# A change to a kernel

A Trainium2 kernel in raw Bass. Each change is traced through the code before it is run; then its result is given, and at the end why.

## The inputs

The reference program's inputs, by name, type and shape:

~~~text
x: float32 [16, 128, 256]
fside_S2_0: float32 [128]
ctx_2048: float32 [16, 128, 256]
g_xattn: float32 [2]
g_ffn: float32 [2]
L0_xattn_k: float32 [16, 256]
L0_ffn_Wr: float32 [256, 8]
L0_ffn_Wg: float32 [8, 256, 176]
L0_ffn_Wu: float32 [8, 256, 176]
L0_ffn_Wd: float32 [8, 176, 256]
L0_ffn_Sg: float32 [256, 704]
L0_ffn_Su: float32 [256, 704]
L0_ffn_Sd: float32 [704, 256]
L0_ffn_Wsg: float32 [256, 1]
L1_ffn_gate_w: float32 [8, 256]
L1_ffn_w_up: float32 [704, 256]
L1_ffn_w_gate: float32 [704, 256]
L1_ffn_w_down: float32 [256, 704]
L1_ffn_up_A: float32 [8, 16, 256]
L1_ffn_up_B: float32 [8, 704, 16]
L1_ffn_gate_A: float32 [8, 16, 256]
L1_ffn_gate_B: float32 [8, 704, 16]
L1_ffn_down_A: float32 [8, 16, 704]
L1_ffn_down_B: float32 [8, 256, 16]
~~~

## The kernel

This version passes the check below. Parts that the changes do not touch are left out, as marked.

~~~python
from contextlib import ExitStack
import concourse.bass as bass
from concourse import mybir
F32 = mybir.dt.float32
F32R = mybir.dt.float32r
BF16 = mybir.dt.bfloat16
I32 = mybir.dt.int32
ALU = mybir.AluOpType
ACT = mybir.ActivationFunctionType
AX_X = mybir.AxisListType.X
P = 128
B = 16
D = 256
DT = D // P
G = 4
BG = B // G
NT = BG * P
NH0, I0 = 16, 8
HALF, QUARTER = I0 // 2, I0 // 4
E = 8
RANK = 16
F0, FS = 176, 704
EJ = E * F0 // P
SJ = -(-FS // P)
TAIL = FS - (SJ - 1) * P
J0 = EJ + SJ
W0T = 4 * P + D
W1T = 4 * P + 2 * P + D + P
W1X = 4 * P + D
W1N = W1X + SJ * W1T
W1K = 8
W1C = W1N // W1K
NR = E + 2
HEADS, HD = 16, 16
HH = P // HD
VA = HD + 1
OS = 32
EPS = 1e-5
MASKED = -10000.0
# ... lines 40 to 45 stand in the diff
TURN_AT = (4, 5, 6, 7)
PHASES = 4
class Count:
    def __init__(self, sem):
        self.sem, self.base, self.n = sem, 0, 0
    def mark(self, ins):
        ins.then_inc(self.sem, 1)
        self.n += 1
    def value(self):
        return self.base + self.n
    def enter(self, g, per, start):
        self.base, self.n = g * per + start, 0
    def leave(self, per, rounds, start):
        assert self.n == per, (self.n, per)
        self.base, self.n = start + per * rounds, 0
def flamingo_kernel(nc, x, ctx_nat, ctx_half, ctx_t, ctx_one, filt, bias, gates, w0, wr, w1, gw, ramp_in, out):
    es = ExitStack()
    with es:
        sb = lambda name, shape, dt=F32: es.enter_context(nc.sbuf_tensor(name, shape, dt))
        sem = lambda name: es.enter_context(nc.semaphore(name))
        bank = [es.enter_context(nc.psum_tensor(f"bank{i}", [P, 1024], F32)) for i in range(4)]
        X = sb("X", [P, B, D])
        ident = sb("ident", [P, P])
        identb = sb("identb", [P, P], BF16)
        ones_blk = sb("ones_blk", [P, NH0, I0])
        neg = sb("neg", [P, 4, P], BF16)
        bias_c = sb("bias_c", [P, 1])
        gate_in = sb("gate_in", [P, 4])
        gate = sb("gate", [P, 4])
        ramp = sb("ramp", [P, E])
# ... lines 76 to 85 left out
        A1 = sb("A1", [P, 17792])
# ... lines 87 to 93 left out
        (toep, ctxN, ctxT, vN, vT, kv_, zr_, z4, stg_) = carve(
            A1, [NH0 * 2 * P, BG * D, BG * D, BG * D, BG * D, 1024, 1024, 8 * HALF * P, 2 * W0T])
        toep = toep.rearrange("p (h c) -> p h c", h=NH0)
# ... lines 97 to 115 left out
        xn, xT = (A1[:, at:at + BG * D] for at in (NH0 * 2 * P, NH0 * 2 * P + 2 * BG * D))
        xn = xn.rearrange("p (b d) -> p b d", b=BG)
        spread = A1[:, NH0 * 2 * P:NH0 * 2 * P + 2 * NT].rearrange("p (r b t) -> p r b t", r=2, b=BG)
# ... lines 119 to 139 left out
        (cst_, cmv_) = carve(A1[:, 16448 + W1C:], [B * 6, B * 2])
        cst, cmv = (v.rearrange("p (b s) -> p b s", b=B) for v in (cst_, cmv_))
        (cvar, ctmp, crs, cnb) = carve(A1[:, 16448 + W1C + D:], [B] * 4)
# ... lines 143 to 150 left out
        dMD = R1[:, 2 * W1N + 18 * NT:2 * W1N + 19 * NT]
        d_tmp = A1[:, 22 * NT:26 * NT]
        dxn = d_tmp.rearrange("p (u b d) -> p u b d", u=2, b=BG)
        dhot = d_tmp.bitcast(BF16).rearrange("p (r b t) -> p r b t", r=2, b=B)
        dsilu, dscaled, dc1, dc2 = (v.rearrange("p (u t) -> p u t", u=2) for v in (dsilu_, dscaled_, dc1_, dc2_))
        (dst_, dmv_, dvar, dtmp, drs, dnb) = carve(dM2_, [B * 6, B * 2, B, B, B, B])
        (dlg_, deq_, dl2_, do1_, do2_, drk, dtop, dctok, cT_) = carve(
            A1[:, 31 * NT:], [B * E, B * E, B * E, B * E, B * E, B, 2 * B, 2 * B, P])
        dstat = dst_.rearrange("p (b s) -> p b s", b=B)
        dmv = dmv_.rearrange("p (b s) -> p b s", b=B)
        dlg, deq, dl2, do1, do2 = (v.rearrange("p (b e) -> p b e", b=B) for v in (dlg_, deq_, dl2_, do1_, do2_))
        cT = cT_[0:2 * B, :]
        d_at = 2 * W1N
        dzH = R1[:, d_at:d_at + 4 * NT].rearrange("p (r t) -> p r t", r=4)
        dzL = R1[:, d_at + 4 * NT:d_at + 8 * NT].rearrange("p (r t) -> p r t", r=4)
        dsH, dsL, dcH, dcL = (R1[:, d_at + i * NT:d_at + (i + 2) * NT].rearrange("p (u t) -> p u t", u=2)
                              for i in (8, 10, 12, 14))
        dwH, dwL = R1[:, d_at + 16 * NT:d_at + 17 * NT], R1[:, d_at + 17 * NT:d_at + 18 * NT]
        dw = dw_.rearrange("p (r t) -> p r t", r=3)
        dz = [dw[:, 0], dw[:, 1], dw[:, 2], dc1[:, 0]]
        assert d_at + 19 * NT <= r_at
        mneg, mtop, msum, mrcp = (small[0:2 * B, 300 + i:301 + i] for i in range(4))
        def w1_tile(j, at, n):
            a0 = W1X + j * W1T + at
            return w1H[:, a0:a0 + n], w1L[:, a0:a0 + n]
        EV = [(0, 0)]
        for j in range(1, SJ):
            EV += [(j, 0), (j - 1, 1)]
        EV.append((SJ - 1, 1))
        NE = len(EV)
# ... lines 181 to 187 stand in the diff
        stg_loaded = [sem("stg_loaded0"), sem("stg_loaded1")]
        wH_ready, wL_ready = sem("wH_ready"), sem("wL_ready")
        gate_ready = sem("gate_ready")
        dve_step = sem("dve_step")
        ve_ready, sd_ready, ln_ready, vN_ready = sem("ve_ready"), sem("sd_ready"), sem("ln_ready"), sem("vN_ready")
        vtp_ready, vT_ready, bvx_ready, w_ready, t_done = (
            sem("vtp_ready"), sem("vT_ready"), sem("bvx_ready"), sem("w_ready"), sem("t_done"))
        zh_ready = sem("zh_ready")
        kv_ready, y_ready, z_ready, z2_ready, o_ready, a_done = (
            sem("kv_ready"), sem("y_ready"), sem("z_ready"), sem("z2_ready"), sem("o_ready"), sem("a_done"))
        xturned, xT_ready, xH_ready, xL_ready = sem("xturned"), sem("xT_ready"), sem("xH_ready"), sem("xL_ready")
        logits_ready, expin_ready, exp_ready, spread_ready, spread_turned, comb_ready = (
            sem("logits_ready"), sem("expin_ready"), sem("exp_ready"), sem("spread_ready"), sem("spread_turned"),
            sem("comb_ready"))
        gu_ready, silu_ready, scaled_ready, h_ready, hH_ready, hL_ready, down_done, b_done = (
            sem("gu_ready"), sem("silu_ready"), sem("scaled_ready"), sem("h_ready"), sem("hH_ready"), sem("hL_ready"),
            sem("down_done"), sem("b_done"))
        kbd_zeroed, qT_turned, qT_ready = sem("kbd_zeroed"), sem("qT_turned"), sem("qT_ready")
        kbd_loaded = [sem("kbd_loaded0"), sem("kbd_loaded1")]
        va_loaded = [sem("va_loaded0"), sem("va_loaded1")]
        stg1_loaded = [sem("stg1_loaded0"), sem("stg1_loaded1")]
        w1H_ready, w1L_ready = sem("w1H_ready"), sem("w1L_ready")
        ot_zeroed, ot_taken, o_turned = sem("ot_zeroed"), sem("ot_taken"), sem("o_turned")
        scores_ready, shifted, exp_done, p_turned, pT_ready, pv_done, o_read, c_done = (
            sem("scores_ready"), sem("shifted"), sem("exp_done"), sem("p_turned"), sem("pT_ready"), sem("pv_done"),
            sem("o_read"), sem("c_done"))
        d_logits, tops_ready, tops_turned, topmax_ready, cexp_ready, c_ready, c_back, ctok_ready = (
            sem("d_logits"), sem("tops_ready"), sem("tops_turned"), sem("topmax_ready"), sem("cexp_ready"),
            sem("c_ready"), sem("c_back"), sem("ctok_ready"))
        hot_ready = [sem("hot_ready0"), sem("hot_ready1")]
        dM_turned, dM_ready, dMD_ready = sem("dM_turned"), sem("dM_ready"), sem("dMD_ready")
        dcb_turned, dcb_ready = sem("dcb_turned"), [sem("dcb_ready0"), sem("dcb_ready1")]
        z_psum, zm_ready, zH_ready, zL_ready = sem("z_psum"), sem("zm_ready"), sem("zH_ready"), sem("zL_ready")
        ev_ready, dsilu_ready, dscaled_ready, ch_ready, sum_ready = (
            sem("ev_ready"), sem("dsilu_ready"), sem("dscaled_ready"), sem("ch_ready"), sem("sum_ready"))
        cH_ready, cL_ready, sH_ready, sL_ready, ddown_done = (
            sem("cH_ready"), sem("cL_ready"), sem("sH_ready"), sem("sL_ready"), sem("ddown_done"))
        w_mixed, w_sum, wsH_ready, wsL_ready, dn_ready, d_done = (
# ... lines 226 to 232 stand in the diff
            sp.dma_start(X[:, 0:BG, :], x[0:BG].rearrange("b p d -> p b d")).then_inc(x0_loaded, 16)
            sp.dma_start(gate_in[:], gates.partition_broadcast(P)).then_inc(gates_loaded, 16)
# ... lines 235 to 244 stand in the diff
            def weights(c, first=False):
                u = c[1] % 2
                n = c[0] * CH + c[1]
                if not first:
                    sp.wait_ge(wL_ready, n - 1)
                sp.dma_start(stg[:, u, :], w0[n]).then_inc(stg_loaded[u], 16)
            weights((0, 0), True)
            weights((0, 1), True)
            def loads(g, n_chunks, more):
                if more:
                    sp.wait_ge(t_done, g + 1)
                    sp.dma_start(ctxN, ctx_nat[bass.ds((g + 1) * BG, BG)].rearrange("b p d -> p b d")
                                 ).then_inc(ctxN_loaded, 16)
                for c in range(n_chunks):
                    weights((g, c + 2))
                    if more and c % 2:
                        s = c // 2
                        sp.wait_ge(z_ready, 1 + NH0 * g + NH0 // 2 * (s + 1))
                        sp.dma_start(ctxT[:, s], ctx_half[bass.ds(g + 1, 1), s].rearrange("a p q t -> (a p) q t")
                                     ).then_inc(ctxT_loaded[s], 16)
            with sp.Fori(0, G - 1) as g:
                loads(g, CH, True)
            loads(G - 1, J0 - CH * (G - 1) - 2, False)
            sp.wait_ge(a_done, 1 + 2 * G)
            if PHASES == 2:
                sp.wait_ge(b_done, 1 + 2 * G)
            def keys(g, r):
                src = ctx_t[bass.ds(g, 1)].rearrange("a p (k b) t -> (a p) b k t", k=DT)
                for h in range(HH):
                    for b in range(2):
                        sp.dma_start(kbd[h * HD:(h + 1) * HD, r, b, :, h, :],
                                     src[h * HD:(h + 1) * HD, 2 * r + b, :, :]).then_inc(kbd_loaded[r], 16)
            def values(g, r):
                sp.dma_start(va[:, r], ctx_one[bass.ds(g * BG + 2 * r, 2)].rearrange("b p h e -> p b h e")
                             ).then_inc(va_loaded[r], 16)
            def weights1(g, r):
                if not isinstance(g, int) or g > 0:
                    sp.wait_ge(w1L_ready, 2 * g + r - 1)
                sp.dma_start(stg1[r], w1[bass.ds(2 * g + r, 1)].rearrange("a p n -> (a p) n")
                             ).then_inc(stg1_loaded[r], 16)
            if PHASES > 2:
                sp.wait_ge(kbd_zeroed, J0 - 1)
# ... lines 287 to 289 left out
                sp.wait_ge(b_done, 1 + 2 * G)
                for r in range(2):
                    weights1(0, r)
                with sp.Fori(0, G - 1) as g:
                    for r in range(2):
                        sp.wait_ge(scores_ready, 8 * g + 4 * r + 4)
                        keys(g + 1, r)
                        weights1(g + 1, r)
                        sp.wait_ge(pv_done, 1 + 8 * g + 4 * r + 4)
                        values(g + 1, r)
                sp.wait_ge(c_done, B)
            if PHASES > 3:
                with sp.Fori(0, G) as g:
                    sp.wait_ge(d_done, 1 + 2 * (g + 1))
                    sp.dma_start(out[bass.ds(g * BG, BG)].rearrange("b p d -> p b d"), X[:, bass.ds(g * BG, BG), :]
                                 ).then_inc(out_stored, 16)
                sp.wait_ge(out_stored, 16 * G)
            else:
                sp.dma_start(out.rearrange("b p d -> p b d"), X[:]).then_inc(out_stored, 16)
                sp.wait_ge(out_stored, 16)
        @block.gpsimd
        def _(pool):
# ... lines 312 to 321 left out
            c.mark(nc.gpsimd.affine_select(out=ones_blk[:], in_=ones_blk[:], compare_op=ALU.is_ge, fill=0.0, base=0,
                                           pattern=[[-I0, NH0], [0, I0]], channel_multiplier=1))
# ... lines 324 to 326 left out
            c.mark(nc.gpsimd.affine_select(out=ones_blk[:], in_=ones_blk[:], compare_op=ALU.is_ge, fill=0.0,
                                           base=I0 - 1, pattern=[[I0, NH0], [0, I0]], channel_multiplier=-1))
# ... lines 329 to 334 left out
            def a_add(g, h):
                u = h % 2
                pool.wait_ge(z_ready, 1 + NH0 * g + h + 1)
                pool.wait_ge(z2_ready, 1 + NH0 * g + max(h - 1, 0))
                nc.gpsimd.tensor_tensor(zh[:, u], zr[:, u, :, 0:HALF, :], zr[:, u, :, HALF:, :], ALU.add
                                        ).then_inc(zh_ready, 1)
                pool.wait_ge(zh_ready, 1 + NH0 * g + h + 1)
# ... lines 342 to 345 left out
            def a_adds(g):
                for c in range(CH - len(SPLIT_AT)):
                    split_low(g, c)
                for h in range(NH0):
                    a_add(g, h)
                    if h in SPLIT_AT:
                        split_low(g, CH - len(SPLIT_AT) + SPLIT_AT.index(h))
# ... lines 353 to 357 left out
            if PHASES > 2:
                pool.wait_ge(h_ready, 1 + J0 * (G - 1))
                for j in range(J0 - 1):
                    nc.gpsimd.memset(kbd_[:, j * 512:(j + 1) * 512], 0.0).then_inc(kbd_zeroed, 1)
            def split_low1(g, r):
                n = 2 * g + r
                pool.wait_ge(w1H_ready, n + 1)
                dst = bass.ds(n * W1C, W1C)
                nc.gpsimd.tensor_tensor(w1L[:, dst], stg1[r], w1H[:, dst].bitcast(F32), ALU.subtract
                                        ).then_inc(w1L_ready, 1)
            if PHASES > 2:
                with pool.Fori(0, G) as g:
                    for r in range(2):
                        split_low1(g, r)
            if PHASES > 3:
                def d_difference(g):
                    nc.gpsimd.tensor_tensor(dMD, dM2[:, bass.ds(g, 1)], dM1[:, bass.ds(g, 1)].bitcast(F32),
                                            ALU.subtract).then_inc(dMD_ready, 1)
                pool.wait_ge(dM_ready, 2 * G)
                d_difference(0)
                with pool.Fori(0, G - 1) as g:
                    pool.wait_ge(zm_ready, 4 * (g + 1))
                    d_difference(g + 1)
        @block.scalar
        def _(act):
            act.wait_ge(gates_loaded, 32)
            nc.scalar.activation(gate[:], gate_in[:], ACT.Tanh).then_inc(gate_ready, 1)
            def normed(g, dst, phase=0):
                act.wait_ge(ln_ready, G * phase + g + 1)
                for b in range(BG):
                    nc.scalar.activation(dst[:, b:b + 1, :], X[:, bass.ds(g * BG + b, 1), :], ACT.Identity,
# ... lines 389 to 395 stand in the diff
                if not first:
                    act.wait_ge(kv_ready, NH0 * g)
                for k in range(DT):
                    nc.scalar.activation(vT[:, k * BG:(k + 1) * BG, :], TV[:, k * NT:(k + 1) * NT], ACT.Copy
                                         ).then_inc(vT_ready, 1)
            def split_high(g, c):
                n = g * CH + c
                act.wait_ge(stg_loaded[c % 2], (g * (CH // 2) + c // 2 + 1) * 16)
                nc.scalar.activation(w0H[:, bass.ds(n, 1), :], stg[:, c % 2:c % 2 + 1, :], ACT.Copy).then_inc(wH_ready, 1)
            a_prep(0, True)
            a_turned(0, True)
            with act.Fori(0, G - 1) as g:
                split_high(g, 0)
                split_high(g, 1)
                a_prep(g + 1)
                for c in range(2, CH):
                    split_high(g, c)
                a_turned(g + 1)
            def norm_one(g, b, dst, phase):
                if b == 0:
                    act.wait_ge(ln_ready, G * phase + g + 1)
                nc.scalar.activation(dst[:, b:b + 1, :], X[:, bass.ds(g * BG + b, 1), :], ACT.Identity,
                                     bias=nb[:, b:b + 1], scale=rs[:, b:b + 1]).then_inc(vN_ready, 1)
            def c_norm_one(g, b):
                if b == 0:
                    act.wait_ge(ln_ready, 2 * G + (1 if isinstance(g, int) and g == 0 else 2))
                t = bass.ds(g * BG + b, 1)
                nc.scalar.activation(qn[:, b:b + 1, :], X[:, t, :], ACT.Identity, bias=cnb[:, t], scale=crs[:, t]
                                     ).then_inc(vN_ready, 1)
            def b_norm(g, b):
                if b == 0:
                    if isinstance(g, int) and g == 0:
                        act.wait_ge(t_done, G)
# ... lines 429 to 431 left out
            def b_turned(g):
                act.wait_ge(xturned, g + 1)
                if not (isinstance(g, int) and g == 0):
# ... lines 435 to 460 left out
            def b_tiles(g, more):
                for j in range(1, J0):
# ... lines 463 to 473 left out
                    if not more and 10 <= j < 14 and PHASES > 2:
# ... lines 475 to 481 left out
            if PHASES > 1:
                for b in range(BG):
                    b_norm(0, b)
            for c in range(J0 - CH * (G - 1)):
                split_high(G - 1, c)
                if PHASES > 1 and c == 1:
                    b_turned(0)
                if PHASES > 1 and c == 3:
                    b_exp(0)
            if PHASES > 1:
# ... lines 492 to 506 left out
            def c_evac(g, k):
                n = 8 * g + k
                act.wait_ge(p_turned, n + 1)
                if isinstance(n, int) and n < 2:
# ... lines 511 to 522 left out
            def d_norm(g):
# ... lines 524 to 528 left out
                for b in range(BG):
                    t = g * BG + b
                    nc.scalar.activation(dxn[:, g % 2, b], X[:, t], ACT.Identity, bias=dnb[:, t:t + 1],
                                         scale=drs[:, t:t + 1]).then_inc(vN_ready, 1)
            def c_steps(g, more):
# ... lines 534 to 547 left out
                if not more and PHASES > 3:
                    d_norm(0)
                    d_norm(1)
            if PHASES > 2:
# ... lines 552 to 562 left out
            def d_choose():
# ... lines 564 to 573 left out
                nc.scalar.activation(cT, bank[2][0:2 * B, 512:512 + P], ACT.Exp, bias=mneg, accum_out=msum
# ... lines 575 to 641 left out
            if PHASES > 3:
# ... lines 643 to 648 left out
        def _(dve):
# ... lines 650 to 660 left out
            def run_all(chain):
                take(chain, len(chain))
            def take(chain, n):
                for op in chain[:n]:
                    op()
                del chain[:n]
            def stats_chain(g, gain):
                return [free(lambda b=b: nc.vector.bn_stats(st[:, b, :], X[:, bass.ds(g * BG + b, 1), :]))
                        for b in range(BG)] + shift_chain(st, mv, ve[:], sd[:], rs[:], nb[:], gain)
            def shift_chain(st, mv, ve, tmp, rs, nb, gain):
# ... lines 671 to 678 left out
                for n in range(3):
# ... lines 680 to 683 left out
                    if n == 2 and gain is not None:
                        chain.append(chained(lambda: nc.vector.scalar_tensor_tensor(
                            out=rs, in0=rs, scalar=gain, in1=tmp, op0=ALU.mult, op1=ALU.mult)))
# ... lines 687 to 694 left out
            def a_kv(g, h, first=False):
# ... lines 696 to 698 left out
                if not first:
                    dve.wait_ge(y_ready, 1 + NH0 * g + h - 1)
                nc.vector.tensor_tensor(
                    kv[:, u], vT[:, :, t0:t0 + I0].unsqueeze(3).to_broadcast([P, 8, I0, I0]),
                    c.unsqueeze(2).to_broadcast([P, 8, I0, I0]), ALU.mult).then_inc(kv_ready, 1)
            def a_z(g, h, first=False):
                u = h % 2
                t0 = h * I0
                c = ctxT[:, h // 8, :, t0 % 64:t0 % 64 + I0]
                dve.wait_ge(y_ready, 1 + NH0 * g + h + 1)
                if not first:
                    dve.wait_ge(zh_ready, NH0 * g + h)
                nc.vector.tensor_tensor(
                    zr[:, u], yb[u].rearrange("p (q i j) -> p q i j", q=8, i=I0),
                    c.unsqueeze(3).to_broadcast([P, 8, I0, I0]), ALU.mult).then_inc(z_ready, 1)
            def a_bias(g):
                dve.wait_ge(vtp_ready, g + 1)
                dve.wait_ge(ctxN_loaded, 16 * (g + 1))
                nc.vector.scalar_tensor_tensor(out=vN, in0=vN, scalar=bias_c[:, 0:1], in1=ctxN,
                                               op0=ALU.mult, op1=ALU.mult).then_inc(bvx_ready, 1)
            def a_skip(g):
                dve.wait_ge(w_ready, g + 1)
                Xg = X[:, bass.ds(g * BG, BG), :]
                link(nc.vector.tensor_tensor(vN, WB[:].rearrange("p (b d) -> p b d", b=BG), ctxN, ALU.mult))
                nc.vector.tensor_tensor(Xg, Xg, vN, ALU.add).then_inc(t_done, 1)
            def a_finish(g):
                for k in range(2):
                    dve.wait_ge(o_ready, 1 + 2 * g + 1 + k)
                    if k == 0:
                        dve.wait_ge(t_done, g + 1)
# ... lines 729 to 746 stand in the diff
                        a_kv(g, h + 2)
                    elif more:
                        if h + 2 == NH0:
# ... lines 750 to 766 stand in the diff
                def first_max(src, mx, dst):
                    wide = lambda v: v.unsqueeze(2).to_broadcast([P, n, E])
                    return [
                        chained(lambda: nc.vector.tensor_reduce(mx, src, AX_X, ALU.max)),
                        chained(lambda: nc.vector.tensor_tensor(eq, src, wide(mx), ALU.is_equal)),
                        chained(lambda: nc.vector.tensor_tensor(eq, eq, order, ALU.mult)),
                        chained(lambda: nc.vector.tensor_reduce(rk, eq, AX_X, ALU.max)),
                        chained(lambda: nc.vector.tensor_tensor(dst, order, wide(rk), ALU.is_equal))]
                return first_max(lg, m1, dst1) + [
                    chained(lambda: nc.vector.scalar_tensor_tensor(out=l2, in0=dst1, scalar=FAR, in1=lg,
                                                                   op0=ALU.mult, op1=ALU.add))] + first_max(l2, m2, dst2)
            def route_chain(g):
                tops = top2_chain(lg[:, :, 0:E], eq, rk[:, :, 0], l2, m1, m2, oh1, oh2)
                def logits():
                    dve.wait_ge(logits_ready, g + 1)
                    step.mark(nc.vector.tensor_copy(lg, TP[:, 0:BG * NR].rearrange("p (b e) -> p b e", b=BG)))
                def shared():
                    dve.wait_ge(dve_step, step.value())
                    nc.vector.tensor_scalar(es_[:, :, E], lg[:, :, E], -1.0, None, ALU.mult).then_inc(expin_ready, 1)
                def total():
                    dve.wait_ge(exp_ready, g + 1)
                    step.mark(nc.vector.tensor_reduce(den[:, 0:BG], es_[:, :, 0:E], AX_X, ALU.add))
                def spread_gate():
                    nc.vector.tensor_copy(spread[:, 1], rcp[:, BG:].unsqueeze(2).to_broadcast([P, BG, P])
                                          ).then_inc(spread_ready, 1)
                return [logits] + tops[:5] + [
                    free(lambda: nc.vector.tensor_tensor(es_[:, :, 0:E], lg[:, :, 0:E],
                                                         m1.unsqueeze(2).to_broadcast([P, BG, E]), ALU.subtract)),
                    shared] + tops[5:] + [
                    chained(lambda: nc.vector.tensor_tensor(oh1, oh1, oh2, ALU.add)),
# ... lines 797 to 811 left out
            def b_hidden(g, j, beside=()):
# ... lines 813 to 818 left out
                if beside:
                    take(beside, 2)
# ... lines 821 to 829 left out
            def c_norm(lo, hi):
                return [free(lambda b=b: nc.vector.bn_stats(cst[:, b, :], X[:, b])) for b in range(lo, hi)
                        ] + shift_chain(cst[:, lo:hi], cmv[:, lo:hi], cvar[:, lo:hi], ctmp[:, lo:hi],
                                        crs[:, lo:hi], cnb[:, lo:hi], HD ** -0.5)
            def b_tiles(g, more):
                if more:
                    norm, route = stats_chain(g + 1, None), route_chain(g + 1)
                else:
                    norm, route = c_norm(0, B - BG) if PHASES > 2 else [], []
                    dve.wait_ge(b_done, 1 + 2 * (G - 1))
                for j in range(1, J0):
                    beside = norm or (route if j > 11 else [])
                    b_hidden(g, j, beside)
                    take(beside, 1)
                    if more and j == J0 - 1:
                        run_all(route)
                    b_low(g, j - 1)
                    take(beside, 2)
# ... lines 848 to 852 left out
            def b_finish(g):
                dve.wait_ge(down_done, 1 + J0 * (g + 1))
                for k in range(2):
                    Xg = X[:, bass.ds(g * BG + 2 * k, 2), :]
                    nc.vector.scalar_tensor_tensor(
                        out=Xg, in0=DN[:, k * 512:(k + 1) * 512].rearrange("p (b d) -> p b d", b=2),
                        scalar=gate[:, 2:3], in1=Xg, op0=ALU.mult, op1=ALU.add).then_inc(b_done, 1)
            def c_shift(g, k, beside=()):
# ... lines 861 to 866 left out
                if beside:
                    take(beside, 2)
# ... lines 869 to 871 left out
                if beside:
                    take(beside, 2)
                dve.wait_ge(dve_step, found)
                if not (isinstance(n, int) and n < 2):
# ... lines 876 to 879 left out
            def c_finish(g, b):
# ... lines 881 to 884 left out
                nc.vector.scalar_tensor_tensor(out=otmp, in0=O[:, :, 0:HD], scalar=gate[:, 1:2],
# ... lines 886 to 888 left out
                Xt = X[:, bass.ds(t, 1), :]
                nc.vector.tensor_tensor(Xt, Xt, otmp.rearrange("p h e -> p (h e)").unsqueeze(1), ALU.add
                                        ).then_inc(c_done, 1)
            def d_shift(lo, hi):
                return [free(lambda b=b: nc.vector.bn_stats(dstat[:, b, :], X[:, b])) for b in range(lo, hi)
# ... lines 894 to 896 left out
            def c_steps(g, more):
                norm = []
                if not more and PHASES > 3:
                    dve.wait_ge(c_done, B - BG)
                for k in range(8):
                    if k and (k < 6 or more):
                        c_shift(g + (k + 2) // 8, (k + 2) % 8, norm)
                    take(norm, 4)
                    if not more and PHASES > 3:
                        if k == 1:
                            norm = d_shift(0, B - BG)
                        if k == 6:
                            run_all(norm)
                        if k == 7:
                            last.extend(d_shift(B - BG, B))
                            dve.wait_ge(c_done, B - 1)
                            take(last, BG - 1)
# ... lines 914 to 922 left out
            def d_choose():
                run_all(last)
# ... lines 925 to 929 left out
                link(nc.vector.tensor_copy(dlg, bank[2][:, 0:B * E].rearrange("p (b e) -> p b e", b=B)))
                tops = top2_chain(dlg, deq, drk, dl2, dtop[:, 0:B], dtop[:, B:], do1, do2)
                run_all(tops[:7])
                dve.wait_ge(dve_step, step.value())
                nc.vector.memset(scrap[:], 0.0).then_inc(tops_ready, 1)
                run_all(tops[7:])
                dve.wait_ge(dve_step, step.value())
                for r, hot in enumerate((do1, do2)):
                    ins = nc.vector.tensor_scalar(dhot[:, r].rearrange("p b (e r) -> p b e r", e=E),
                                                  hot.unsqueeze(3).to_broadcast([P, B, E, RANK]), LORA_ALPHA, None,
                                                  ALU.mult)
                    ins.then_inc(hot_ready[r], 1)
                    if r == 0:
                        dve.wait_ge(tops_turned, 1)
                        link(nc.vector.tensor_reduce(mtop, bank[2][0:2 * B, 512:512 + P], AX_X, ALU.max))
# ... lines 945 to 948 left out
                nc.vector.tensor_copy(dctok, bank[2][:, 512 + P:512 + P + 2 * B]).then_inc(ctok_ready, 1)
# ... lines 950 to 1011 left out
            def d_finish(g):
                dve.wait_ge(dn_ready, 1 + g + 1)
                for k in range(2):
                    Xg = X[:, bass.ds(g * BG + 2 * k, 2), :]
                    nc.vector.scalar_tensor_tensor(
                        out=Xg, in0=DN[:, k * 512:(k + 1) * 512].rearrange("p (b d) -> p b d", b=2),
                        scalar=gate[:, 3:4], in1=Xg, op0=ALU.mult, op1=ALU.add).then_inc(d_done, 1)
            def d_first(g):
                d_rows(g, 0, 0)
                d_low_first(g, 0)
                d_rows(g, 1, 0)
                d_rows(g, 0, 1)
                d_low_first(g, 1)
                d_low_sum(g, 0)
            def d_tiles(g, more):
                for j in range(2, SJ):
                    d_rows(g, j, 0)
                    d_rows(g, j - 1, 1)
                    if more and j == SJ - 1:
                        d_low_x(g + 1)
                    d_low_first(g, j)
                    d_low_sum(g, j - 1)
                d_rows(g, SJ - 1, 1)
                d_low_sum(g, SJ - 1)
                if more:
                    dve.wait_ge(dn_ready, 1 + g)
                    d_split_z(g + 1)
                    dve.wait_ge(zL_ready, 4 * (g + 2))
                d_mix(g)
                if more:
                    d_first(g + 1)
                d_finish(g)
# ... lines 1044 to 1063 stand in the diff
            start = step.value()
            with dve.Fori(0, G - 2) as g:
                step.enter(g, per, start)
                a_heads(g, True)
                a_finish(g)
            step.leave(per, G - 2, start)
            a_heads(G - 2, True)
            a_finish(G - 2)
            a_heads(G - 1, False)
            a_finish(G - 1)
            if PHASES > 1:
                b_low_x(0)
                b_hidden(0, 0)
                per = N_STATS + N_ROUTE
                start = step.value()
                with dve.Fori(0, G - 1) as g:
                    step.enter(g, per, start)
                    b_tiles(g, True)
                    b_finish(g)
                step.leave(per, G - 1, start)
                b_tiles(G - 1, False)
                b_finish(G - 1)
            if PHASES > 2:
                dve.wait_ge(b_done, 1 + 2 * G)
                nc.vector.memset(OT, 0.0).then_inc(ot_zeroed, 1)
                norm = c_norm(B - BG, B)
                take(norm, 14)
                c_shift(0, 0, norm)
                c_shift(0, 1, norm)
                run_all(norm)
# ... lines 1094 to 1101 left out
            if PHASES > 3:
                dve.wait_ge(c_done, B)
# ... lines 1104 to 1109 left out
        def _(pe):
            pe.wait_ge(consts_ready, 8)
            def a_turn(g, first=False):
                pe.wait_ge(vN_ready, BG * (g + 1))
# ... lines 1114 to 1120 left out
            def a_block_sums(g, first=False):
                pe.wait_ge(bvx_ready, g + 1)
                if not first:
                    pe.wait_ge(t_done, g)
                ob = ones_blk[:].rearrange("p a b -> p (a b)")
                for k in range(2):
                    mm = nc.tensor.matmul(WB[:, k * 512:(k + 1) * 512], ob, vN[:, 2 * k:2 * k + 2, :],
                                          start=True, stop=True)
                mm.then_inc(w_ready, 1)
            def a_conv(g, h):
                u = h % 2
                pe.wait_ge(toep_loaded[0 if h < TOEP_H else 1], 16)
                pe.wait_ge(kv_ready, NH0 * g + h + 1)
                if h >= 2:
                    pe.wait_ge(z_ready, 1 + NH0 * g + h - 1)
                else:
                    pe.wait_ge(z_ready, 1 + NH0 * g)
                y = yb[u]
                n = BG * I0 * I0
                diag, off = toep[:, h, 0:P], toep[:, h, P:2 * P]
                kv0 = kv[:, u, 0:BG].rearrange("p q i j -> p (q i j)")
                kv1 = kv[:, u, BG:2 * BG].rearrange("p q i j -> p (q i j)")
                nc.tensor.matmul(y[:, 0:n], diag, kv0, start=True, stop=False, skip_group_check=True)
                nc.tensor.matmul(y[:, n:2 * n], diag, kv1, start=False, stop=False, skip_group_check=True)
                nc.tensor.matmul(y[:, n:2 * n], off, kv0, start=False, stop=True, skip_group_check=True
                                 ).then_inc(y_ready, 1)
            def a_sum(g):
                pe.wait_ge(z2_ready, 1 + NH0 * (g + 1))
                pe.wait_ge(a_done, 1 + 2 * g)
                for b in range(BG):
                    for k in range(DT):
                        for i in range(QUARTER):
                            mm = nc.tensor.matmul(OB[:, b * D + k * P:b * D + (k + 1) * P], z2[:, k * BG + b, i, :],
                                                  ident[:], start=(i == 0), stop=(i == QUARTER - 1),
                                                  skip_group_check=True)
# ... lines 1156 to 1164 stand in the diff
                    if h == TURN_A:
                        a_turn(g + 1)
                    if h == BIAS_A + 2:
                        a_block_sums(g + 1)
                for h in range(2):
                    a_conv(g + 1, h)
                a_sum(g)
            def b_turn(g):
                pe.wait_ge(vN_ready, BG * (G + g + 1))
                if isinstance(g, int) and g == 0:
                    pe.wait_ge(t_done, G)
                else:
                    pe.wait_ge(comb_ready, g)
                for k in range(DT):
                    for b in range(BG):
                        mm = nc.tensor.transpose(TP[:, (k * BG + b) * P:(k * BG + b + 1) * P],
                                                 xn[:, b, k * P:(k + 1) * P], ident[:])
                mm.then_inc(xturned, 1)
            def b_logits(g):
                pe.wait_ge(xT_ready, g + 1)
                for b in range(BG):
                    for k in range(DT):
                        mm = nc.tensor.matmul(TP[:, b * NR:(b + 1) * NR], xT[:, k, b * P:(b + 1) * P], wr_sb[:, k],
                                              start=(k == 0), stop=(k == DT - 1), skip_group_check=True)
                mm.then_inc(logits_ready, 1)
            def b_spread(g):
                pe.wait_ge(spread_ready, g + 1)
                for r in range(2):
                    for b in range(BG):
                        mm = nc.tensor.transpose(TP[:, (r * BG + b) * P:(r * BG + b + 1) * P], spread[:, r, b],
# ... lines 1195 to 1227 left out
            def b_tiles(g, more):
                for j in range(1, J0):
# ... lines 1230 to 1236 left out
                    if not more and j == 15 and PHASES > 2:
                        pe.wait_ge(vN_ready, BG * (2 * G + 1))
# ... lines 1239 to 1249 left out
            def c_scores(g, k):
# ... lines 1251 to 1254 left out
                if not (isinstance(n, int) and n < 2):
# ... lines 1256 to 1287 left out
            def c_turn_q(g, b):
                pe.wait_ge(vN_ready, BG * (2 * G + g) + b + 1)
# ... lines 1290 to 1293 left out
            def d_turn(g):
                pe.wait_ge(vN_ready, BG * (3 * G + g + 1))
# ... lines 1296 to 1302 left out
            def c_steps(g, more):
# ... lines 1304 to 1319 left out
                if not more and PHASES > 3:
# ... lines 1321 to 1348 left out
            def d_weights(g):
                if g >= 2:
                    pe.wait_ge(dcb_ready[g % 2], 1)
                for r in range(2):
                    for b in range(BG):
                        q = r * B + g * BG + b
# ... lines 1355 to 1358 left out
            def d_choose():
# ... lines 1360 to 1366 left out
                nc.tensor.transpose(bank[2][0:2 * B, 512:512 + P], dtop, ident[:]).then_inc(tops_turned, 1)
# ... lines 1368 to 1370 left out
                nc.tensor.matmul(bank[2][:, 512 + P:512 + P + 2 * B], cT, ident[0:2 * B, 0:2 * B], start=True,
# ... lines 1372 to 1455 left out
            for h in range(2, NH0):
                a_conv(G - 1, h)
                if PHASES > 1:
# ... lines 1459 to 1463 left out
            if PHASES > 1:
                b_spread(0)
            if PHASES > 1:
# ... lines 1467 to 1471 left out
            if PHASES > 2:
# ... lines 1473 to 1482 left out
            if PHASES > 3:
# ... lines 1484 to 1491 left out
def kernel(**inputs):
# ... lines 1493 to 1526 left out
    ctx_one = np.concatenate([a["ctx_2048"].reshape(B, P, HEADS, HD), np.ones((B, P, HEADS, 1), np.float32)], 3)
# ... lines 1528 to 1541 left out
    out = nc.dram_tensor("out", (B, P, D), F32, kind="ExternalOutput").ap()
# ... lines 1543 to 1545 left out
~~~

## The check

Each version is built for the chip and then run in the instruction-level simulator with its race detector on. The run must end, and the outputs must be finite and agree with the reference within bounds. A version can fail by a data race, a semaphore race, a deadlock, NaN or inf, wrong values, a read of memory that it has not written, or a refusal by the build. The simulator fills memory that was never written with NaN and refuses most reads of bytes that still belong to an earlier tile. The race detector takes semaphore waits and drains, with what follows from them, as order. Queue order serves between TensorE's matmuls and transposes, except in the row-tile case below; on another engine it does not order a compute instruction's write after an earlier compute instruction's read, whatever the distance. It also counts as data races, when nothing orders them, two engines on one PSUM bank and 32-partition quadrant, reads included; two matmuls from different row tiles of one tiling mode into one bank and quadrant; and two Pool instructions in which different Q7 cores both read or both write the same 16 partitions, the cores being counted from each operand's start partition. A wait on an engine's compute instruction covers its earlier compute instructions. Most reads of SBUF or PSUM bytes last written under another tensor's name are refused, padding included.

## Change 1, to the kernel above

~~~diff
--- before.py
+++ after.py
@@ -40,6 +40,7 @@
 FAR = -1e30
 LORA_ALPHA = 2.0
 RSQRT_GUESS = 0x5F3759DF
+NORM_A = 4
 LEAD = 3
 TURN_A, BIAS_A = 6, 8
 TOEP_H = 4
@@ -181,7 +182,7 @@
         Z_ORDER = (0, 2, 1, 3)
         at_ev = {ev: i for i, ev in enumerate(EV)}
         consts_ready = sem("consts_ready")
-        x0_loaded, xrest_loaded = sem("x0_loaded"), sem("xrest_loaded")
+        x0_loaded, x1_loaded, xrest_loaded = sem("x0_loaded"), sem("x1_loaded"), sem("xrest_loaded")
         gates_loaded, small_loaded, toep_loaded = sem("gates_loaded"), sem("small_loaded"), [sem("toep_loaded0"), sem("toep_loaded1")]
         ctxN_loaded = sem("ctxN_loaded")
         ctxT_loaded = [sem("ctxT_loaded0"), sem("ctxT_loaded1")]
@@ -226,7 +227,7 @@
             sem("w_mixed"), sem("w_sum"), sem("wsH_ready"), sem("wsL_ready"), sem("dn_ready"), sem("d_done"))
         out_stored = sem("out_stored")
         block = es.enter_context(nc.Block())
-        SPLIT_AT = (7, 15)
+        SPLIT_AT = (5, 10, 15)
         CH = 4
         @block.sync
         def _(sp):
@@ -235,10 +236,11 @@
             sp.dma_start(bias_c[:], bias.rearrange("(p a) -> p a", a=1)).then_inc(gates_loaded, 16)
             for s in range(2):
                 sp.dma_start(ctxT[:, s], ctx_half[0, s]).then_inc(ctxT_loaded[s], 16)
+            sp.dma_start(X[:, BG:2 * BG, :], x[BG:2 * BG].rearrange("b p d -> p b d")).then_inc(x1_loaded, 16)
             sp.dma_start(toep[:, 0:TOEP_H], filt[:, 0:TOEP_H]).then_inc(toep_loaded[0], 16)
             sp.dma_start(ctxN, ctx_nat[0:BG].rearrange("b p d -> p b d")).then_inc(ctxN_loaded, 16)
             sp.dma_start(toep[:, TOEP_H:], filt[:, TOEP_H:]).then_inc(toep_loaded[1], 16)
-            sp.dma_start(X[:, BG:B, :], x[BG:B].rearrange("b p d -> p b d")).then_inc(xrest_loaded, 16)
+            sp.dma_start(X[:, 2 * BG:B, :], x[2 * BG:B].rearrange("b p d -> p b d")).then_inc(xrest_loaded, 16)
             sp.dma_start(ramp[:], ramp_in.partition_broadcast(P)).then_inc(small_loaded, 16)
             sp.dma_start(wr_sb[:], wr.rearrange("p (k n) -> p k n", k=DT)).then_inc(small_loaded, 16)
             sp.dma_start(gw_sb[:], gw.rearrange("p (k n) -> p k n", k=DT)).then_inc(small_loaded, 16)
@@ -389,7 +391,7 @@
                                          bias=nb[:, b:b + 1], scale=rs[:, b:b + 1]).then_inc(vN_ready, 1)
             def a_prep(g, first=False):
                 if not first:
-                    act.wait_ge(w_ready, g)
+                    act.wait_ge(t_done, g)
                 normed(g, vN)
             def a_turned(g, first=False):
                 act.wait_ge(vtp_ready, g + 1)
@@ -729,18 +731,22 @@
                     Xg = X[:, bass.ds(g * BG + 2 * k, 2), :]
                     nc.vector.tensor_tensor(Xg, Xg, OB[:, k * 512:(k + 1) * 512].rearrange("p (b d) -> p b d", b=2),
                                             ALU.add).then_inc(a_done, 1)
-            def a_stats(g, gain, now):
-                dve.wait_ge(vN_ready, BG * (now + 2))
-                run_all(stats_chain(g, gain))
             def a_heads(g, more):
+                norm = []
                 route = route_chain(0) if PHASES > 1 and not more else []
                 for h in range(LEAD, NH0 + LEAD if more else NH0):
                     if h < NH0:
                         a_z(g, h)
                     else:
                         a_z(g + 1, h - NH0)
-                    beside = route if h > 8 else []
-                    take(beside, 2)
+                    if more and h == NORM_A:
+                        dve.wait_ge(vN_ready, BG * (g + 2))
+                        if not isinstance(g, int):
+                            norm = stats_chain(g + 2, gate[:, 0:1])
+                        elif more and PHASES > 1:
+                            norm = stats_chain(0, None)
+                    beside = norm or (route if h > 8 else [])
+                    take(beside, 1 if more else 2)
                     if h + 2 < NH0:
                         if h + 2 == NH0 // 2:
                             dve.wait_ge(ctxT_loaded[1], 16 * (g + 1))
@@ -750,17 +756,13 @@
                             dve.wait_ge(vT_ready, 2 * (g + 2))
                             dve.wait_ge(ctxT_loaded[0], 16 * (g + 2))
                         a_kv(g + 1, h + 2 - NH0)
-                    take(beside, 2)
+                    take(beside, 1 if more else 2)
                     if more and h == BIAS_A:
                         a_bias(g + 1)
                     if more and h == NH0:
                         a_skip(g + 1)
-                    if h == NH0 + 1:
-                        if not isinstance(g, int):
-                            a_stats(g + 2, gate[:, 0:1], g)
-                        elif PHASES > 1:
-                            a_stats(0, None, g)
                 run_all(route)
+                run_all(norm)
             def top2_chain(lg, eq, rk, l2, m1, m2, dst1, dst2):
                 n = lg.shape[1]
                 order = ramp[:].unsqueeze(1).to_broadcast([P, n, E])
@@ -1044,20 +1046,21 @@
             dve.wait_ge(x0_loaded, 16)
             dve.wait_ge(gate_ready, 1)
             run_all(stats_chain(0, gate[:, 0:1]))
-            a_bias(0)
+            dve.wait_ge(x1_loaded, 16)
+            norm = stats_chain(1, gate[:, 0:1])
+            take(norm, 2 * BG + 1)
+            dve.wait_ge(vN_ready, BG)
+            run_all(norm)
             dve.wait_ge(vT_ready, 2)
             dve.wait_ge(ctxT_loaded[0], 16)
             for h in range(2):
                 a_kv(0, h, True)
-            a_skip(0)
+            a_bias(0)
             for h in range(LEAD):
                 a_z(0, h, h < 2)
                 a_kv(0, h + 2)
-                if h == 0:
-                    dve.wait_ge(xrest_loaded, 16)
-                    dve.wait_ge(vN_ready, BG)
-                    norm = stats_chain(1, gate[:, 0:1])
-                take(norm, 9)
+                if h == 1:
+                    a_skip(0)
             dve.wait_ge(xrest_loaded, 16)
             dve.wait_ge(small_loaded, 16 * 3)
             per = N_STATS + 1
@@ -1156,9 +1159,9 @@
                     if b % 2:
                         mm.then_inc(o_ready, 1)
             a_turn(0, True)
-            a_block_sums(0, True)
             a_conv(0, 0)
             a_conv(0, 1)
+            a_block_sums(0, True)
             with pe.Fori(0, G - 1) as g:
                 for h in range(2, NH0):
                     a_conv(g, h)
~~~

### Trace

1. The hunks in order.
- `NORM_A = 4` is a new constant.
- `x1_loaded` is a new semaphore.
- `SPLIT_AT` becomes `(5, 10, 15)`; it steers Pool `split_low` and, through `wL_ready`, the `stg` loads.
- The load of `X[:, BG:B]` is cut into `X[:, 4:8]` on `x1_loaded` and `X[:, 8:16]` on `xrest_loaded`.
- `a_prep` waits on `t_done` instead of `w_ready`.
- `a_stats` goes; its chain is now spread from `h == NORM_A` in `a_heads`, touching `st, mv, ve, sd, rs, nb`, `dve_step` and `ln_ready`.
- The DVE prologue runs group 1's statistics first, then `a_kv`, `a_bias(0)`, and `a_skip(0)` at `h == 1`.
- On PE, `a_block_sums(0)` moves behind `a_conv(0, 0)` and `a_conv(0, 1)`.

2. X loads. Who reads groups 1, 2 and 3, and after which wait? Group 1 is read by `stats_chain(1)` after `dve.wait_ge(x1_loaded, 16)`. Groups 2 and 3 are read in the Fori trips g=0 and 1 as `g + 2`, after `dve.wait_ge(xrest_loaded, 16)`. ScalarE reads them only after `ln_ready`, which follows. The DMAs write disjoint bytes and each semaphore has one DMA. Closed.

3. Prologue statistics. `take(norm, 2 * BG + 1)` issues nine operations before `wait_ge(vN_ready, BG)`. Can they overwrite what ScalarE still reads, `rs` and `nb`? Four are `bn_stats` into `st`. The shift chain is partly left out; its argument order and the count fit four aggregates into `mv` and one more operation, with `rs` and `nb` later. ScalarE reads only `rs`, `nb` and X, so those nine are harmless if the hidden lines match the count.

4. Does the last operation of chain 0, which probably reads `mv` and signals `ln_ready`, race with chain 1's aggregates on DVE? The Trainium skill warns that same-engine waits are often required. The first aggregate must wait for chain 1's four `bn_stats`, issued after that last operation; a wait on those covers earlier DVE instructions. The new `bn_stats` write of `st` follows aggregates of chain 0 that its own later chained waits already covered. After `vN_ready >= 4`, `rs` and `nb` are free. Closed as far as printed.

5. PE and DVE start order. Can it cycle? DVE: chain 1, `vT_ready >= 2`, kv0, kv1, `a_bias(0)`, z0 (y_ready 2), kv2 (y_ready 2), z1 (y_ready 3), kv3 (y_ready 3), `a_skip(0)` (w_ready 1), z2. PE: turn, conv0 (kv_ready 1), conv1 (kv_ready 2), block sums (bvx_ready 1), then conv2. Both convs have their kv before `a_bias`, and the block sums need only `a_bias`. z2 needs `zh_ready >= 2` from Pool adds 0 and 1, behind `split_low(0, 0)`, which needs only ScalarE's `split_high(0, 0)`. No cycle.

6. The `vN` buffer. ScalarE's `a_prep(1)` could now run early, since `ln_ready` reaches 2 before `a_bias(0)` and `a_skip(0)`, which both touch `vN`. The new line `act.wait_ge(t_done, g)` gives `t_done >= 1`, the completion of the last operation in `a_skip(0)`, which comes after every use of vN for group 0, the matmul reads included through `w_ready`. Middle trip g=1: `ln_ready` 4 can precede `a_skip(2)` at h=16, but `a_prep(3)` waits `t_done >= 3`. It holds there too.

7. Statistics within the loop. At h=4 of trip g, DVE waits `vN_ready >= 4(g+2)`: 8 at g=0, 12 at g=1, 16 at g=2. Could ScalarE depend on DVE beyond h=4? ScalarE needs stg chunks 4g and 4g+1, then `t_done >= g+1` and `ln_ready >= g+2`, both from earlier. Chunk 4g+1 waits `wL_ready >= 4g`, the split at Pool h=15 of trip g-1, which needs `a_z(g-1, 15)`, already issued. No PE work stands in the path, so it resolves.

8. Counts. Trips h=3..18; from h=4 to 18 there are 15 trips of two takes, 30 operations, then `run_all(norm)`. The old prologue consumed the chain in three takes of 9, at most 27 operations, so it fits, and `run_all` closes the remainder. Marks per trip remain `N_STATS + 1` with the link of `a_skip`, so the `leave` assertion holds. Closures read `step.value()` when issued, hence a link issued between them would be counted.

9. Pool splits: `CH - len(SPLIT_AT)` = 1 upfront, then chunks 1, 2, 3 at h=5, 10, 15; all four once. SP: chunk 4g+2 waits wL 4g+1 (upfront), chunk 4g+3 waits 4g+2 (h=5), chunk 4g+4 waits 4g+3 (h=10), chunk 4g+5 waits 4g+4 (h=15). `ctxT[:, 0]` for g+1 is queued behind the h=5 split and is needed at DVE h=14. ScalarE's `a_turned(g+1)` sits behind chunk 4g+3, also available after h=5, while DVE needs `vT_ready` at h=14. PE's `a_turn(g+1)` at h=6 feeds `a_bias` at h=8. No cycle.

10. Last group, g=3. ScalarE order: `b_norm(0)`, splits 0 and 1, `b_turned(0)`, splits 2 and 3, `b_exp(0)`. Does `b_exp` hang on chunk 15? That load waits wL 14, Pool h=5, needing z(3,5), while the route chain starts only at h>8. Pool's h=10 split needs split_high 2, behind `xturned`, whose transposes need `vN_ready` 20 and `t_done` 4. The calls of `b_turn` are left out. Before the h=10 split DVE can reach z(3,11), so the turn likely has room.

11. Phase B statistics now start at h=4 of `a_heads(2)`. X group 0 was finished by `a_finish(0)` in trip 0, and trip 1's step waits cover it. Early `ln_ready` 5 might let ScalarE write `xn` over `ctxN` before `a_skip(3)`; `act.wait_ge(t_done, G)` in `b_norm` bars it. `xT` lies over `vN` and follows `xturned`, itself after `t_done` 4.

12. PSUM: the moved block sums write WB beside DVE's reads of yb. The loop already places `a_block_sums(g+1)` among convs and z reads, and yb, TV, WB and OB sum to 1+1+2+2+2 banks, eight, if disjoint; their definitions are left out.

13. No fault is found. The riskiest access is ScalarE's rewrite of `vN` for the next group, closed by `act.wait_ge(t_done, g)`; second is the nine early chain operations, resting on hidden lines. The forecast is a pass.

Verdict before the run: it passes the check (chance of passing: 87 in 100).

### Result

The version passed the check.

## Why change 1 passed

A near version failed with a data race:

~~~text
RaceCondition: Single-core race (core 0)
WRITE(A1) without proper synchronization with prior op READ(A1) which is DVE instruction #117, but this WRITE is only synchronized with DVE instructions through #114.
Prior Instruction I-2209 : DVE TensorTensor out=[dt.float32@X_set:R[DVE_tmp_2216][[4096, 128], [1, 1024]]] in=[dt.float32@X_set:R[DVE_tmp_2216][[4096, 128], [1, 1024]], dt.float32@A1_set+6144:[[17792, 128], [1, 1024]]] op=AluOpType.add  update:S[t_done]++1
[cut]
~~~

From that version to this one (the hunks that bear on the fault; 6 others are left out):

~~~diff
--- before.py
+++ after.py
@@ -391,5 +392,5 @@
             def a_prep(g, first=False):
                 if not first:
-                    act.wait_ge(w_ready, g)
+                    act.wait_ge(t_done, g)
                 normed(g, vN)
             def a_turned(g, first=False):
~~~

The easiest place to break is `vN`, which ScalarE rewrites for the next group while DVE may still be in `a_skip`. In the kernel before the change, `act.wait_ge(w_ready, g)` alone did not cover `a_skip`. The protection came through `ln_ready`, because `a_stats` ran at `h == NH0 + 1`, after `a_skip` at `h == NH0`.

Spreading the chain from `NORM_A` can raise `ln_ready` before `a_skip(g + 1)`, so that cover goes. `act.wait_ge(t_done, g)` replaces it: `t_done` is raised by the add that reads `vN` last.

The near version kept `w_ready`; that it also raised `ln_ready` early is inferred, since its other hunks are left out. Its message names that add as DVE instruction #117, `update:S[t_done]++1`, reading `A1_set+6144`. By `carve`, 4096 + 1024 + 1024 = 6144 is the start of `vN`. The unordered write was covered only through #114. The message does not name the writer; likely it is the `normed` activation into `vN`. The register-held X address places the add in the DVE loop, as `a_skip(g + 1)`.

The rule is the check's: a cross-engine write after a read needs a wait that covers the read. `w_ready` covers the PE block sums and the `a_bias` before them. The new prologue also puts chain 1 before `a_skip(0)`, and the same wait covers that.

On a chip. No chip run of this version is shown, and a pass in the simulator leaves that open.

The trace in hindsight. The forecast was right. Step 6 decided it: it names the early `ln_ready`, the two DVE users of `vN`, and the `t_done` wait, with `t_done >= 1` for `a_prep(1)` and `t_done >= 3` for `a_prep(3)`; both recount correctly.

Step 5 is false in one detail: `z2` does not need Pool adds 0 and 1. Pool itself waits `zh_ready >= 1 + NH0 * g + h + 1` right after its add `h`, so the count starts from 1, and `zh_ready >= 2` asks only for add 0, the last reader of the `zr` half that `z2` overwrites. By the same count DVE can reach z(3,12), one further than step 10 says, before the h=10 split. Neither changes the conclusion that there is no cycle.

Steps 3 and 4 rest on the left-out body of `shift_chain`; the pass settles that the nine early operations do not race. Step 8's statement that three takes of 9 consumed the chain leans on its unseen length. Step 10 rests on the left-out calls of `b_turn`, and step 12 on left-out bank definitions; the pass shows no hang and no bank conflict there.

To carry over. When a statistics chain is moved ahead of another operation on its engine, check whether its completion semaphore was also what guarded that operation's buffer, and find the wait that now covers the buffer's last reader.
